# A change to a kernel

A Trainium2 kernel in raw Bass. Each change is traced through the code before it is run; then its result is given, and at the end why.

## The inputs

From the reference program:

~~~python
kernel_name = 'mk_xattn_ffn_d1_seqx_r8_f4d3d4'
~~~

The reference program's inputs, by name, type and shape:

~~~text
x: float32 [64, 64, 256]
ctx_512: float32 [64, 64, 64]
L0_xattn_Wq: float32 [2048, 256]
L0_xattn_w_kc_q: float32 [16, 128, 192]
L0_xattn_w_kc_kv: float32 [16, 128, 64]
L0_xattn_W_qr: float32 [16, 192, 64]
L0_xattn_W_kr: float32 [16, 64, 64]
L0_xattn_Wo: float32 [256, 2048]
L0_ffn_w1: float32 [1024, 256]
L0_ffn_w2: float32 [256, 1024]
~~~

## The kernel

This version passes the check below. Parts that the changes do not touch are left out, as marked.

~~~python
from contextlib import ExitStack
import numpy as np
import concourse.bass as bass
from concourse import mybir
F32 = mybir.dt.float32
F32R = mybir.dt.float32r
BF16 = mybir.dt.bfloat16
I32 = mybir.dt.int32
ALU = mybir.AluOpType
ACT = mybir.ActivationFunctionType
AX = mybir.AxisListType
P = 128
B, S, D = 64, 64, 256
L, DC = 64, 64
H, K = 16, 128
DCQ, R = 192, 64
F = 1024
HP = H // 2
KC = D // P
FC = F // P
NT = B * S // P
BB = 4
# ... lines 23 to 26 left out
EPS_LN = 1e-5
EPS_Q = 1e-5
EPS_N = 1e-12
# ... lines 30 to 35 left out
NEWTON = 3
RSQRT_OPS = 3 * NEWTON + 2
PRE = RSQRT_OPS + 5
KR = 8
# ... lines 40 to 45 stand in the diff
        place = [(nc.sbuf_base + 63) // 64 * 64]
        def sb(name, shape, dt, at=None):
            size = int(np.prod(shape[1:])) * (2 if dt == BF16 else 4)
            where = place[0] if at is None else at[0]
            assert where + size <= nc.sbuf_top, name
            t = nc.alloc_sbuf_tensor_at(name, list(shape), dt, offset=where)
            (place if at is None else at)[0] = where + (size + 63) // 64 * 64
            return t
        xs = sb("xs", [P, NT, D], F32)
        ah = sb("ah", [P, KC, H * DC], F32R)
        al = sb("al", [P, KC, H * DC], F32R)
        bh = sb("bh", [P, HP, D], F32R)
        bl = sb("bl", [P, HP, D], F32R)
        em = sb("em", [P, 2, P], F32R)
        ident = sb("ident", [P, P], F32)
        ones = sb("ones", [P, P], F32)
# ... lines 62 to 73 left out
        least, wfactor = [sb(n, [P, 4], F32) for n in ("least", "wfactor")]
        level = sb("level", [P, 4], F32)
# ... lines 76 to 80 left out
        at = [base]
        kvn = sb("kvn", [P, NT + 1, DC], F32, at)
        kvs = sb("kvs", [P, NT, DC], F32, at)
        kvt = sb("kvt", [P, KR, P], F32, at)
# ... lines 85 to 87 left out
        shift = sb("shift", [P, 2, 512], F32R, at)
        red = sb("red", [P, 2, P], F32, at)
        free = at[0]
        at = [free]
        qf = sb("qf", [P, 2, HP, TB], F32, at)
        pe32 = sb("pe32", [P, 2, 2, 512], F32, at)
        late = at[0]
# ... lines 95 to 107 left out
        ffn = at[0]
        g = sb("g", [P, GB, F], F32, at)
        tq = sb("tq", [P, F], F32, at)
        qb = sb("qb", [P, 2, F], BF16, at)
        qt = sb("qt", [P, 2, FC, P], BF16, at)
        wo_s = sb("wo_s", [P, H, D], F32, [late])
        at = [ffn]
        wkv_s = sb("wkv_s", [P, H, DC], F32, at)
# ... lines 116 to 134 stand in the diff
                hps[0][:, 0:512], hps[0][:, 512:1024], hps[1][:, 0:512], hps[1][:, 512:1024]]
# ... lines 136 to 146 stand in the diff
        names += """x_scale_steps x_scaled x_rounded hidden gelu_done g_squared g_maxima
            g_scale_steps norm_steps g_scaled g_rounded products outputs kvt_turned kvt_copied""".split()
        sem = {n: ctx.enter_context(nc.semaphore(n)) for n in names}
# ... lines 150 to 152 left out
        def rsqrt(e, v, y, t, done, n):
            def step(ins):
                nonlocal n
                n = n + 1
                ins.then_inc(done, 1)
                e.wait_ge(done, n)
# ... lines 159 to 165 left out
        XPARTS = [0, 4, 16, NT]
        XLOADS = [0, 4, 16, 24, NT]
        def statistics(dve, first, last):
            for t in range(first, last + 1):
                if t < last:
                    if t >= 4:
                        dve.wait_ge(sem["bn_means"], t - 3)
                    if t in XLOADS[:4]:
                        dve.wait_ge(sem[f"x_loaded{XLOADS.index(t)}"], 16)
                    dve.bn_stats(st6[:, t % 4, :], xs[:, t, :]).then_inc(sem["bn_stats"], 1)
                if t > first:
                    dve.wait_ge(sem["bn_stats"], t)
                    dve.bn_aggr(mv[:, t - 1, :], st6[:, (t - 1) % 4, :]).then_inc(sem["bn_means"], 1)
        def reciprocal_deviations(dve, part):
            c = slice(XPARTS[part], XPARTS[part + 1])
            n = part * (RSQRT_OPS + 2) + 1
            dve.wait_ge(sem["bn_means"], XPARTS[part + 1])
            dve.tensor_scalar(nw[0][:, c], mv[:, c, 1], EPS_LN, None, ALU.add).then_inc(sem["rstd_steps"], 1)
            dve.wait_ge(sem["rstd_steps"], n)
            rsqrt(dve, nw[0][:, c], rstd[:, c], nw[1][:, c], sem["rstd_steps"], n)
            dve.scalar_tensor_tensor(out=nmean[:, c], in0=mv[:, c, 0], scalar=-1.0, in1=rstd[:, c], op0=ALU.mult, op1=ALU.mult).then_inc(sem["rstd_steps"], 1)
        cos_t = cst[:, 0:DC]
        em_c = cst[:, 2 * DC:2 * DC + 2 * P]
        id_c = cst[:, 2 * DC + 2 * P:]
        hd = DC // 2
        def wide(t):
            return t.unsqueeze(1).to_broadcast([P, B // 2, t.shape[-1]])
# ... lines 193 to 220 left out
        def free_bank(pe, *use):
            n = USES.index(use)
            if n >= 2:
# ... lines 224 to 229 left out
                    pe.wait_ge(sem["gelu_done"], 2 * a + b[0] + 1)
                if kind == "k":
# ... lines 232 to 238 stand in the diff
                pool.wait_ge(sem["rstd_steps"], (XPARTS.index(t) + 1) * (RSQRT_OPS + 2))
            pool.tensor_scalar(xn[:, t % 2, :], xs[:, t, :], rstd[:, t:t + 1], nmean[:, t:t + 1], ALU.mult, ALU.add).then_inc(sem["x_normed"], 1)
        def x_hi(act, k):
            act.wait_ge(sem["xt_made"], k + 1)
            at_least(act, sem["queries"], 4 * (k - 1))
            act.activation(xh[:, k % 2, :, :], turn_bank("x", k).rearrange("p (c t) -> p c t", t=TB), ACT.Copy).then_inc(sem["xt_hi"], 1)
        def x_t(pe, k):
            pe.wait_ge(sem["x_normed"], 2 * k + 2)
            free_bank(pe, "x", k)
            for c in range(KC):
                for t in range(2):
                    m = pe.transpose(turn_bank("x", k)[:, c * TB + t * P:c * TB + (t + 1) * P], xn[:, t, c * P:(c + 1) * P], ident[:, :])
            m.then_inc(sem["xt_made"], 1)
        def x_lo(dve, k):
# ... lines 253 to 396 stand in the diff
                def shift_rows(u):
                    p = u % 2
                    sp.wait_ge(sem["row_maxima"], u + 1)
                    at_least(sp, sem["shifted"], 2 * (u - 1))
                    for gg in range(2):
                        sp.dma_start(shift[BB * gg:BB * gg + 2, p, :].bitcast(F32).rearrange("b (k s) -> b k s", s=32),
                                     nmax[:, p, 32 * gg:32 * gg + 32].bitcast(F32)).then_inc(sem[f"shift_rows{p}"], 16)
                def rinv_rows(u):
                    p = u % 2
                    sp.wait_ge(sem["rinv_steps"], 2 * u + 2)
                    at_least(sp, sem["rinv_spread"], 32 * (u - 1))
# ... lines 408 to 410 left out
                def rinv_spread(u):
                    p = u % 2
                    sp.wait_ge(sem[f"rinv_stored{p}"], 32 * (u // 2 + 1))
                    at_least(sp, sem["ctx_divided"], 2 * u)
                    for half in range(2):
                        rows = rinv_d[p, :, :, :].rearrange("b g n -> (b g) n")[half:4 - half:3 - 2 * half, :]
                        sp.dma_start(rb[64 * half:64 * half + 64, :, :], rows.partition_broadcast(64)).then_inc(sem["rinv_spread"], 16)
                def turn_x(t):
                    sp.wait_ge(sem["x_rounded"], t + 1)
                    at_least(sp, sem["hidden"], 2 * (t - 1))
                    sp.dma_start_transpose(xqt[:, t % 2, :, :], xq[:, t % 2, :]).then_inc(sem[f"xqt_turned{t % 2}"], 16)
                def turn_g(t):
                    sp.wait_ge(sem["g_rounded"], t + 1)
                    at_least(sp, sem["products"], t - 1)
                    sp.dma_start_transpose(qt[:, t % 2, :, :], qb[:, t % 2, :]).then_inc(sem[f"gqt_turned{t % 2}"], 16)
# ... lines 426 to 433 stand in the diff
                        turn_x(n - 5)
                    if n % 2 and tile(n - 10):
# ... lines 436 to 452 stand in the diff
                sp.wait_ge(sem["out_stored1"], 16 * (NT // 2))
            @block.gpsimd
            def _(pool):
                def ctx_lo(u, b):
                    pool.wait_ge(sem["ctx_hi"], 2 * u + b + 1)
                    at_least(pool, sem["projected"], u - 1)
                    pool.tensor_tensor(cl[:, u % 2, :, b * S:(b + 1) * S], cr[:, :, b * S:(b + 1) * S],
                                       ch[:, u % 2, :, b * S:(b + 1) * S].bitcast(F32), ALU.subtract).then_inc(sem["ctx_lo"], 1)
                def centre(t):
# ... lines 462 to 465 left out
                    pool.tensor_scalar(yc[:, t % YR, :], xs[:, t, :], -float(D), xsum[:, t:t + 1], ALU.mult, ALU.add).then_inc(sem["x_centred"], 1)
                def x_round(t):
                    pool.wait_ge(sem["x_scale_steps"], 2 * (t // 2 + 1))
                    at_least(pool, sem["x_rounded"], t)
                    pool.tensor_scalar(xa[:, :], yc[:, t % YR, :], c1[:, t:t + 1], MAGIC, ALU.mult, ALU.add).then_inc(sem["x_scaled"], 1)
                    pool.wait_ge(sem["x_scaled"], t + 1)
                    at_least(pool, sem[f"xqt_turned{t % 2}"], 16 * (t // 2))
                    pool.tensor_scalar(xq[:, t % 2, :], xa[:, :], 1.0, -MAGIC, ALU.mult, ALU.add).then_inc(sem["x_rounded"], 1)
                def g_round(t):
                    pool.wait_ge(sem["g_scale_steps"], 2 * (t // 2 + 1))
                    at_least(pool, sem["g_rounded"], t)
                    pool.tensor_scalar(tq[:, :], g[:, t % GB, :], c2[:, t:t + 1], MAGIC, ALU.mult, ALU.add).then_inc(sem["g_scaled"], 1)
                    pool.wait_ge(sem["g_scaled"], t + 1)
                    at_least(pool, sem[f"gqt_turned{t % 2}"], 16 * (t // 2))
                    pool.tensor_scalar(qb[:, t % 2, :], tq[:, :], 1.0, -MAGIC, ALU.mult, ALU.add).then_inc(sem["g_rounded"], 1)
                def ternary(k):
# ... lines 482 to 487 stand in the diff
                    if n % 2 == 0 and tile(n - 6):
                        x_round(n - 6)
# ... lines 490 to 497 left out
                    if n % 2 == 0 and tile(n + 4):
                        norm_x(pool, n + 4)
# ... lines 500 to 507 stand in the diff
                    act.wait_ge(sem["queries"], 4 * k + b + 1)
                    at_least(act, sem["scores"], 2 * (k - 1))
                    act.activation(qf[:, k % 2, 2 * b:2 * b + 2, :], turn_bank("q", k, b).rearrange("p (h t) -> p h t", t=TB), ACT.Copy).then_inc(sem["q_copied"], 1)
                def kvt_out(m):
                    act.wait_ge(sem["kvt_turned"], m)
                    at_least(act, sem["scores"], 4 * m - 3)
                    act.activation(kvt[:, 4 * m % KR:4 * m % KR + 4, :], turn_bank("k", m).rearrange("p (i c) -> p i c", c=P), ACT.Copy).then_inc(sem["kvt_copied"], 1)
# ... lines 515 to 519 left out
                def ctx_hi(u, b):
                    act.wait_ge(sem["ctx_divided"], 2 * u + b + 1)
                    at_least(act, sem["projected"], u - 1)
                    act.activation(ch[:, u % 2, :, b * S:(b + 1) * S], cr[:, :, b * S:(b + 1) * S], ACT.Copy).then_inc(sem["ctx_hi"], 1)
                def square_x(t):
# ... lines 525 to 527 left out
                    act.activation(sqj[:, 0:D], yc[:, t % YR, :], ACT.Square, scale=float(D) ** -0.5, accum_out=hscale(stat, t)).then_inc(sem["x_squared"], 1)
                def gelu(t, half):
                    act.wait_ge(sem["hidden"], 2 * t + half + 1)
                    if half == 0:
                        act.wait_ge(sem["norm_steps"], NORM_STEPS * (t // 2 + 1))
                        at_least(act, sem["g_scaled"], t - GB + 1)
                        at_least(act, sem["g_maxima"], t - GB + 1)
                        at_least(act, sem["g_squared"], t - GB + 1)
                    act.activation(g[:, t % GB, 512 * half:512 * half + 512], turn_bank("h", t, half), ACT.Gelu, scale=hscale(scl, t)).then_inc(sem["gelu_done"], 1)
                def square_g(t):
                    act.wait_ge(sem["gelu_done"], 2 * t + 2)
                    at_least(act, sem["g_squared"], t)
                    act.wait_ge(sem["x_squared"], min(t + 5, NT))
                    act.activation(sqj[:, :], g[:, t % GB, :], ACT.Square, scale=float(F) ** -0.5, accum_out=gscale(stat, t)).then_inc(sem["g_squared"], 1)
                def w_sum(k):
                    w, s = ((w1_s, "w1_loaded"), (w2_s, "w2_loaded"))[k]
                    act.wait_ge(sem[s], 16)
                    at_least(act, sem["w_abs_sums"], k)
                    act.activation(wabs_s[:, :], w[:, :, :].rearrange("p a n -> p (a n)"), ACT.Abs,
                                   accum_out=wabs[:, k:k + 1]).then_inc(sem["w_abs_sums"], 1)
# ... lines 548 to 553 stand in the diff
                        x_hi(act, 1)
                for n in range(LAST):
                    k, b = n // 2 + 1, 2 * (n % 2)
                    if n % 2 == 0 and tile(n - 7):
                        gelu(n - 7, 0)
                        gelu(n - 7, 1)
                        if tile(n):
                            act.activation(warm[:, n // 2:n // 2 + 1], ones[:, 0:1], ACT.Exp)
# ... lines 562 to 588 left out
            @block.tensor
            def _(pe):
                def kv_t(m):
                    free_bank(pe, "k", m)
                    for i in range(4):
# ... lines 594 to 599 stand in the diff
                    for j in range(2):
                        o = turn_bank("q", k, b)[:, j * TB:(j + 1) * TB]
                        cols = slice((2 * b + j) * P, (2 * b + j + 1) * P)
                        for c in range(KC):
                            pe.matmul(o, ah[:, c, cols], xh[:, k % 2, c, :], start=(c == 0), stop=False)
                            pe.matmul(o, ah[:, c, cols], xl[:, k % 2, c, :], start=False, stop=False)
                            m = pe.matmul(o, al[:, c, cols], xh[:, k % 2, c, :], start=False, stop=(c == KC - 1))
                    m.then_inc(sem["queries"], 1)
                def scores(u):
# ... lines 609 to 614 stand in the diff
                    for b in range(2):
                        cols = slice((u % 2) * P + b * S, (u % 2) * P + (b + 1) * S)
                        for gg in range(2):
                            src, dst = slice(64 * gg, 64 * gg + 64), slice(64 * (gg ^ b), 64 * (gg ^ b) + 64)
                            m = pe.matmul(SB[b][dst, :], kvt[src, (u - gg) % KR, b * L:(b + 1) * L], qf[src, k % 2, :, cols], start=True, stop=False, skip_group_check=True)
                    m.then_inc(sem["scores"], 1)
                def turned(u):
# ... lines 622 to 627 left out
                    if u == 3:
                        pe.wait_ge(sem["w_abs_sums"], 2)
                        pe.matmul(T[:, 2 * P:2 * P + 2], ones[:, :], wabs[:, :], start=True, stop=True).then_inc(sem["w_totals"], 1)
                    if u == 4:
                        pe.wait_ge(sem["w_mean_steps"], 3)
                    pe.transpose(T[:, 0:P], red[:, u % 2, :], ident[:, :]).then_inc(sem["red_turned"], 1)
                def shifts(u):
                    pe.wait_ge(sem[f"shift_rows{u % 2}"], 32 * (u // 2 + 1))
                    for b in range(2):
                        pe.matmul(SB[b], em[:, b, :], shift[:, u % 2, :], start=False, stop=True, skip_group_check=True).then_inc(sem["shifted"], 1)
# ... lines 638 to 657 left out
                def fold_out(q):
                    if q == 3:
                        pe.wait_ge(sem["b_lo_done"], 3)
                    for j in range(2):
                        for gg in range(2):
                            h = 2 * (2 * q + j) + gg
                            m = pe.matmul(FOLD[q][gg * DC:(gg + 1) * DC, j * D:(j + 1) * D], wkv_s[:, h, :], wo_s[:, h, :], start=True, stop=True,
                                          skip_group_check=True)
# ... lines 666 to 674 left out
                def down(t):
                    pe.wait_ge(sem[f"gqt_turned{t % 2}"], 16 * (t // 2 + 1))
                    pe.wait_ge(sem["residuals"], min(t + 8, NT))
                    if t == 0:
                        pe.wait_ge(sem["w_ternary"], 2)
                    at_least(pe, sem["outputs"], t)
# ... lines 681 to 686 stand in the diff
                        x_t(pe, 1)
                for n in range(LAST):
# ... lines 689 to 698 left out
                    if n == 3:
                        pe.wait_ge(sem["b_lo_done"], HP // 2)
# ... lines 701 to 721 left out
                    if tile(n - 1):
                        if n == 1:
                            pe.wait_ge(sem["b_lo_done"], 2)
                            pe.wait_ge(sem["kv_swapped"], 32)
# ... lines 726 to 730 left out
            @block.vector
            def _(dve):
                def quadrant_max(u, b):
# ... lines 734 to 740 stand in the diff
                    dve.wait_ge(sem["exp_done"], 2 * u + b + 1)
                    if b == 0:
                        at_least(dve, sem["red_turned"], u)
                    dve.tensor_reduce(red[:, (u + 1) % 2, 64 + 16 * b:80 + 16 * b], pe32[:, u % 2, b, :].rearrange("p (k s) -> p k s", s=32),
                                      AX.X, ALU.add, apply_transpose=True).then_inc(sem["quad_sums"], 1)
# ... lines 746 to 750 left out
                def row_sum(u):
                    hi = slice(64, 96)
                    dve.wait_ge(sem["red_turned"], u + 2)
                    dve.tensor_reduce(rs[hi, u % 2, :].rearrange("p (g s) -> p g s", s=32),
                                      T[hi, 0:P].rearrange("p (g a s) -> p g s a", g=2, a=2), AX.X, ALU.add).then_inc(sem["rinv_steps"], 1)
# ... lines 756 to 758 left out
                def divide(u, b):
# ... lines 760 to 763 left out
                    dve.tensor_tensor(cr[:, :, b * S:(b + 1) * S], CB[b].rearrange("p (h s) -> p h s", s=S),
                                      rb[:, b, :].rearrange("p (h s) -> p h s", s=S), ALU.mult).then_inc(sem["ctx_divided"], 1)
# ... lines 766 to 784 left out
                    dve.scalar_tensor_tensor(out=gm[:, c], in0=amax[:, p + 2, 2:4], scalar=FLOOR2, in1=level[:, 2:4], op0=ALU.max, op1=ALU.mult).then_inc(sem["g_scale_steps"], 1)
                    dve.wait_ge(sem["g_scale_steps"], 2 * p + 1)
                    dve.reciprocal(c2[:, c], gm[:, c]).then_inc(sem["g_scale_steps"], 1)
                def norms(j):
                    c = slice(2 if j >= NB else 0, 2 if j < 2 else 4)
                    v, r, t, m, s = fw[0][:, c], fw[1][:, c], fw[2][:, c], amax[:, j, c], scl[:, j, c]
                    done, n = sem["norm_steps"], NORM_STEPS * j
# ... lines 792 to 798 left out
                    dve.scalar_tensor_tensor(out=v, in0=stat[:, j, c], scalar=1.0, in1=least[:, c], op0=ALU.mult, op1=ALU.max).then_inc(done, 1)
                    dve.wait_ge(done, n + 1)
                    rsqrt(dve, v, r, t, done, n + 1)
                    dve.scalar_tensor_tensor(out=t, in0=r, scalar=1.0, in1=m, op0=ALU.mult, op1=ALU.mult).then_inc(done, 1)
                    dve.wait_ge(done, n + NORM_STEPS - 1)
                    dve.scalar_tensor_tensor(out=s, in0=t, scalar=EPS_Q, in1=wfactor[:, c], op0=ALU.max, op1=ALU.mult).then_inc(done, 1)
                def finish(t):
# ... lines 806 to 808 left out
                    dve.scalar_tensor_tensor(out=yo[:, t % 2, :], in0=O[:, D:2 * D], scalar=gscale(scl, t),
                                             in1=xs[:, t, :], op0=ALU.mult, op1=ALU.add).then_inc(sem["outputs"], 1)
                def w_means():
                    dve.wait_ge(sem["w_totals"], 1)
                    total = T[:, 2 * P:2 * P + 2]
                    dve.tensor_scalar(wmean[:, 0:2], total, 1.0 / (F * D), EPS_Q, ALU.mult, ALU.max).then_inc(sem["w_mean_steps"], 1)
                    for k in range(2):
                        dve.tensor_scalar(wfactor[:, 2 * k:2 * k + 2], total[:, k:k + 1].to_broadcast([P, 2]), 1.0 / (F * D * 127.0), EPS_Q / 127.0,
                                          ALU.mult, ALU.max).then_inc(sem["w_mean_steps"], 1)
# ... lines 818 to 820 left out
                def ternary(n):
                    k, w = n // 2, (w1_s, w2_s)[n // 2]
                    if n % 2 == 0:
                        dve.tensor_scalar(w[:, :, :], w[:, :, :], wscale[:, k:k + 1], 1.0, ALU.mult, ALU.min).then_inc(sem["w_rounded"], 1)
                    else:
                        dve.wait_ge(sem["w_rounded"], n)
                        dve.tensor_scalar(w[:, :, :], w[:, :, :], -1.0, MAGIC, ALU.max, ALU.add).then_inc(sem["w_rounded"], 1)
                def b_lo(q):
# ... lines 829 to 834 stand in the diff
                reciprocal_deviations(dve, 1)
                for n in range(LAST):
# ... lines 837 to 839 left out
                        quadrant_max(n, 1)
                    if tile(n - 4):
# ... lines 842 to 849 stand in the diff
                        row_sum(n - 1)
                    if tile(n - 2):
                        divide(n - 2, 0)
                        divide(n - 2, 1)
                    if n % 2 and k + 1 < NB:
                        x_lo(dve, k + 1)
# ... lines 856 to 859 left out
                    if n % 2 == 0 and tile(n - 8):
                        g_max(n - 8)
                        g_max(n - 7)
                        g_scale((n - 8) // 2)
                        if tile(n - 10):
# ... lines 865 to 872 stand in the diff
                    if tile(n - 10) and (n % 2 or not tile(n - 8)):
                        finish(n - 10)
                    if n == 0:
# ... lines 876 to 883 stand in the diff
    sin, cos = np.repeat(np.sin(a), 2, axis=-1), np.repeat(np.cos(a), 2, axis=-1)
    sin[:, :DC // 2] *= -1
    c = np.zeros((P, 2 * DC + 2 * BB * P + P), np.float32)
    c[:, 0:DC], c[:, DC:2 * DC] = np.tile(cos, (2, 1)), np.tile(sin, (2, 1))
    for b in range(BB):
        for gg in range(2):
            at = 2 * DC + b * P + gg * 64
# ... lines 891 to 921 left out
~~~

## The check

Each version is built for the chip and then run in the instruction-level simulator with its race detector on. The run must end, and the outputs must be finite and agree with the reference within bounds. A version can fail by a data race, a semaphore race, a deadlock, NaN or inf, wrong values, a read of memory that it has not written, or a refusal by the build. The simulator fills memory that was never written with NaN and refuses most reads of bytes that still belong to an earlier tile.

## Change 1, to the kernel above

~~~diff
--- before.py
+++ after.py
@@ -40,6 +40,7 @@
 YR = 4
 GB = 4
 LAST = NT + 10
+WARM = 10
 NORM_STEPS = RSQRT_OPS + 3
 def build(nc, x, kv, wq, wk_t, wqr, wkr_t, wkv, wo_t, w1_t, w2_t, consts, out):
     with ExitStack() as ctx:
@@ -116,19 +117,21 @@
         w1_s = sb("w1_s", [P, KC, F], F32, at)
         w2_s = sb("w2_s", [P, FC, D], F32, at)
         wabs_s = sb("wabs_s", [P, F * KC], F32, at)
-        at = [free]
-        wq_s = sb("wq_s", [P, H, D], F32, at)
+        wq_s = sb("wq_s", [P, H, D], F32, [free])
+        at_s = sb("at_s", [P, HP, D], F32, [free + 4 * H * D])
+        at = [late]
         wk_a = sb("wk_a", [P, H, K], F32, at)
         wk_b = sb("wk_b", [DCQ - P, H, K], F32, at)
-        wqr_a = sb("wqr_a", [P, H, R], F32, at)
         wqr_b = sb("wqr_b", [DCQ - P, H, R], F32, at)
         wkr_s = sb("wkr_s", [P, HP, DC], F32, at)
         t_s = sb("t_s", [P, HP, K], F32, at)
         d_s = sb("d_s", [P, 2, HP, DC], F32, at)
-        at_s = sb("at_s", [P, HP, D], F32, at)
+        cst = sb("cst", [P, 2 * DC + 3 * P], F32, at)
+        assert at[0] <= ffn
+        at = [ffn]
+        wqr_a = sb("wqr_a", [P, H, R], F32, at)
         kv_s = sb("kv_s", [P, B // 2, DC], F32, at)
         rot = sb("rot", [P, B // 2, DC], F32, at)
-        cst = sb("cst", [P, 2 * DC + 3 * P], F32, at)
         ps = [ctx.enter_context(nc.psum_tensor(f"ps{i}", [P, 512], F32)) for i in range(4)]
         hps = [ctx.enter_context(nc.psum_tensor(f"hps{i}", [P, 1024], F32)) for i in range(2)]
         bank = [ps[0][:, :], ps[1][:, :], ps[2][:, :], ps[3][:, :],
@@ -136,11 +139,11 @@
         QB, CB, SB, T, O = bank[0:2], bank[2:4], bank[4:6], bank[6], bank[7]
         rinv_d = nc.dram_tensor("rinv_d", [2, 2, 2, 512], F32, kind="Internal").ap()
         names = []
-        names += """qr_k_loaded0 qr_k_loaded1 kr_loaded wq_loaded0 wq_loaded1 kv_loaded consts_loaded x_loaded0 x_loaded1
+        names += """qr_loaded0 qr_loaded1 k_loaded0 k_loaded1 kr_loaded wq_loaded0 wq_loaded1 kv_loaded consts_loaded x_loaded0 x_loaded1
             x_loaded2 x_loaded3 wkv_loaded w1_loaded w2_loaded wo_loaded kv_swapped shift_rows0 shift_rows1 rinv_stored0 rinv_stored1
             rinv_spread xqt_turned0 xqt_turned1 gqt_turned0 gqt_turned1 out_stored0 out_stored1""".split()
-        names += """const_set eps_set t_made t_copied d_made d_copied at_made at_act at_dve a_made a_hi a_lo_done rope_steps rope_done kvt_made
-            kvt_act kvt_dve bn_stats bn_means rstd_steps""".split()
+        names += """const_set shift_zeroed eps_set t_made t_copied d_made d_copied at_made at_act at_dve a_made a_hi a_lo_done rope_steps rope_done kvt_made
+            kvt_copied_first bn_stats bn_means rstd_steps""".split()
         names += """b_made b_hi_done b_lo_done w_abs_sums w_totals w_mean_steps w_rounded w_ternary""".split()
         names += """x_normed xt_made xt_hi xt_lo queries q_copied scores quad_maxima red_turned row_maxima shifted exp_done
             quad_sums rinv_steps contexts ctx_divided ctx_hi ctx_lo projected residuals x_centred x_squared x_maxima""".split()
@@ -232,7 +235,7 @@
                     pe.wait_ge(sem["kvt_copied"], a)
         DB = [bank[4], bank[5], bank[0], bank[1]]
         AT = [bank[2], bank[3], bank[6], bank[7]]
-        AB = [bank[4], bank[5], bank[1], bank[2]]
+        AB = [bank[4], bank[5], bank[2], bank[3]]
         def norm_x(pool, t):
             at_least(pool, sem["xt_made"], t // 2)
             if t in XPARTS[1:3]:
@@ -253,144 +256,6 @@
             dve.wait_ge(sem["xt_hi"], k + 1)
             dve.tensor_tensor(xl[:, k % 2, :, :].rearrange("p c t -> p (c t)"), turn_bank("x", k),
                               xh[:, k % 2, :, :].bitcast(F32).rearrange("p c t -> p (c t)"), ALU.subtract).then_inc(sem["xt_lo"], 1)
-        with nc.Block() as block:
-            @block.sync
-            def _(sp):
-                sp.dma_start(cst[:, 0:2 * DC + 2 * P], consts[:, 0:2 * DC + 2 * P]).then_inc(sem["consts_loaded"], 16)
-                sp.dma_start(kv_s[:, :, :], kv).then_inc(sem["kv_loaded"], 16)
-                sp.dma_start(id_c, consts[:, 2 * DC + 2 * BB * P:]).then_inc(sem["consts_loaded"], 16)
-                sp.dma_start(xs[:, 0:XLOADS[1], :], x[:, 0:XLOADS[1], :]).then_inc(sem["x_loaded0"], 16)
-                sp.wait_ge(sem["rope_done"], 1)
-                sp.wait_ge(sem["wq_loaded1"], 16)
-                sp.dma_start(kvs[0:DC, :, :], kvn[DC:P, 0:NT, :]).then_inc(sem["kv_swapped"], 16)
-                sp.dma_start(kvs[DC:P, :, :], kvn[0:DC, 0:NT, :]).then_inc(sem["kv_swapped"], 16)
-            @block.gpsimd
-            def _(pool):
-                pool.memset(ones[:, :], 1.0).then_inc(sem["const_set"], 1)
-                for k, w in ((0, D), (1, F)):
-                    pool.memset(least[:, 2 * k:2 * k + 2], EPS_N ** 2 * (EPS_LN * D ** 2 if k == 0 else 1.0) / w).then_inc(sem["eps_set"], 1)
-                pool.memset(level[:, 0:2], -1.0 / 127.0).then_inc(sem["eps_set"], 1)
-                pool.memset(level[:, 2:4], 1.0 / 127.0).then_inc(sem["eps_set"], 1)
-                pool.memset(shift[:, :, :].bitcast(F32), 0.0).then_inc(sem["const_set"], 1)
-                pool.memset(red[:, :, :], 1.0).then_inc(sem["const_set"], 2)
-                pool.wait_ge(sem["rstd_steps"], RSQRT_OPS + 2)
-                for t in range(2):
-                    norm_x(pool, t)
-            @block.scalar
-            def _(act):
-                for hh in range(2):
-                    hs = slice(hh * H // 2, (hh + 1) * H // 2)
-                    done = sem[f"qr_k_loaded{hh}"]
-                    act.dma_start(wqr_a[:, hs, :], wqr[0:P, hs, :]).then_inc(done, 16)
-                    act.dma_start(wk_a[:, hs, :], wk_t[0:P, hs, :]).then_inc(done, 16)
-                    act.dma_start(wqr_b[:, hs, :], wqr[P:DCQ, hs, :]).then_inc(done, 16)
-                    act.dma_start(wk_b[:, hs, :], wk_t[P:DCQ, hs, :]).then_inc(done, 16)
-                for e in range(2):
-                    act.dma_start(wkr_s[R * e:R * e + R, :, :], wkr_t.rearrange("r (j e) d -> r j e d", e=2)[:, :, e, :]).then_inc(sem["kr_loaded"], 16)
-                for hh in range(2):
-                    hs = slice(hh * H // 2, (hh + 1) * H // 2)
-                    act.dma_start(wq_s[:, hs, :], wq[:, hs, :]).then_inc(sem[f"wq_loaded{hh}"], 16)
-                act.dma_start(xs[:, XLOADS[1]:XLOADS[2], :], x[:, XLOADS[1]:XLOADS[2], :]).then_inc(sem["x_loaded1"], 16)
-                for q in range(4):
-                    act.wait_ge(sem["t_made"], q + 1)
-                    for e in range(2):
-                        half = slice(R * e, R * e + R)
-                        act.activation(t_s[half, 2 * q:2 * q + 2, :], bank[q][half, :].rearrange("p (j e k) -> p j e k", e=2, k=K)[:, :, e, :],
-                                       ACT.Copy).then_inc(sem["t_copied"], 1)
-                for q in range(2):
-                    for e in range(2):
-                        act.wait_ge(sem["d_made"], 2 * q + e + 1)
-                        act.activation(d_s[:, e, 4 * q:4 * q + 4, :], DB[2 * q + e][:, 0:4 * DC].rearrange("p (j d) -> p j d", d=DC),
-                                       ACT.Copy).then_inc(sem["d_copied"], 1)
-                act.wait_ge(sem["kvt_made"], 1)
-                act.activation(kvt[:, 0:4, :], bank[6].rearrange("p (i c) -> p i c", c=P), ACT.Copy).then_inc(sem["kvt_act"], 1)
-                for q in (0, 2):
-                    act.wait_ge(sem["at_made"], q + 1)
-                    act.activation(at_s[:, 2 * q:2 * q + 2, :], AT[q].rearrange("p (j d) -> p j d", d=D), ACT.Copy).then_inc(sem["at_act"], 1)
-                for q in range(4):
-                    act.wait_ge(sem["a_made"], q + 1)
-                    act.activation(ah[:, q % 2, (q // 2) * 512:(q // 2 + 1) * 512], AB[q], ACT.Copy).then_inc(sem["a_hi"], 1)
-                    if q == 1:
-                        x_hi(act, 0)
-            @block.tensor
-            def _(pe):
-                for j in range(HP):
-                    if j % 4 == 0:
-                        pe.wait_ge(sem[f"qr_k_loaded{j // 4}"], 64)
-                    o = bank[j // 2][:, (j % 2) * 2 * K:(j % 2 + 1) * 2 * K]
-                    pair = slice(2 * j, 2 * j + 2)
-                    pe.matmul(o, wqr_a[:, pair, :].rearrange("p e r -> p (e r)"), wk_a[:, pair, :].rearrange("p e k -> p (e k)"), start=True, stop=False)
-                    m = pe.matmul(o, wqr_b[:, pair, :].rearrange("p e r -> p (e r)"), wk_b[:, pair, :].rearrange("p e k -> p (e k)"), start=False, stop=True)
-                    if j % 2:
-                        m.then_inc(sem["t_made"], 1)
-                pe.wait_ge(sem["kr_loaded"], 32)
-                for q in range(2):
-                    pe.wait_ge(sem["t_copied"], 4 * q + 4)
-                    for j in range(4):
-                        for e in range(2):
-                            half = slice(R * e, R * e + R)
-                            m = pe.matmul(DB[2 * q + e][:, j * DC:(j + 1) * DC], t_s[half, 4 * q + j, :], wkr_s[half, 4 * q + j, :],
-                                          start=True, stop=True, skip_group_check=True)
-                            if j == 3:
-                                m.then_inc(sem["d_made"], 1)
-                pe.wait_ge(sem["rope_done"], 2)
-                pe.wait_ge(sem["consts_loaded"], 32)
-                pe.wait_ge(sem["const_set"], 6)
-                for q in range(2):
-                    for i in range(4):
-                        u = 4 * q + i if 4 * q + i < KR - 1 else NT - 1
-                        m = pe.transpose(bank[6 + q][:, i * P:(i + 1) * P], kvn[:, u:u + 2, :].rearrange("p j d -> p (j d)"), ident[:, :])
-                    m.then_inc(sem["kvt_made"], 1)
-                for j in range(HP):
-                    if j % 4 == 0:
-                        pe.wait_ge(sem[f"wq_loaded{j // 4}"], 16)
-                        pe.wait_ge(sem["d_copied"], 2 * (j // 4) + 2)
-                    if j == 4:
-                        pe.wait_ge(sem["kvt_act"], 1)
-                    if j == 6:
-                        pe.wait_ge(sem["kvt_dve"], 1)
-                    for e in range(2):
-                        m = pe.matmul(AT[j // 2][DC * e:DC * e + DC, (j % 2) * D:(j % 2 + 1) * D], d_s[:, e, j, :], wq_s[:, 2 * j + e, :],
-                                      start=True, stop=True, skip_group_check=True)
-                    if j % 2:
-                        m.then_inc(sem["at_made"], 1)
-                for q in range(4):
-                    if q % 2 == 0:
-                        pe.wait_ge(sem["at_act"], q // 2 + 1)
-                        pe.wait_ge(sem["at_dve"], q // 2 + 1)
-                    for j in range(4):
-                        m = pe.transpose(AB[q][:, j * P:(j + 1) * P], at_s[:, 4 * (q // 2) + j, (q % 2) * P:(q % 2 + 1) * P], ident[:, :])
-                    m.then_inc(sem["a_made"], 1)
-                    if q == 1:
-                        x_t(pe, 0)
-            @block.vector
-            def _(dve):
-                def a_lo(q):
-                    dve.wait_ge(sem["a_hi"], q + 1)
-                    o = slice((q // 2) * 512, (q // 2 + 1) * 512)
-                    dve.tensor_tensor(al[:, q % 2, o], AB[q], ah[:, q % 2, o].bitcast(F32), ALU.subtract).then_inc(sem["a_lo_done"], 1)
-                dve.wait_ge(sem["consts_loaded"], 32)
-                dve.tensor_copy(ident[:, :], id_c).then_inc(sem["const_set"], 1)
-                dve.tensor_copy(em[:, :, :], em_c.rearrange("p (b c) -> p b c", c=P)).then_inc(sem["const_set"], 1)
-                dve.wait_ge(sem["kv_loaded"], 16)
-                dve.tensor_tensor(kvn[:, 0:NT, :], kv_s[:, :, :], wide(cos_t), ALU.mult).then_inc(sem["rope_steps"], 1)
-                dve.tensor_tensor(rot[:, :, 0:hd], kv_s[:, :, hd:DC], wide(cst[:, DC:DC + hd]), ALU.mult).then_inc(sem["rope_steps"], 1)
-                dve.tensor_tensor(rot[:, :, hd:DC], kv_s[:, :, 0:hd], wide(cst[:, DC + hd:2 * DC]), ALU.mult).then_inc(sem["rope_steps"], 1)
-                dve.wait_ge(sem["rope_steps"], 3)
-                dve.tensor_tensor(kvn[:, 0:NT, :], kvn[:, 0:NT, :], rot[:, :, :], ALU.add).then_inc(sem["rope_done"], 1)
-                dve.wait_ge(sem["rope_done"], 1)
-                dve.tensor_copy(kvn[:, NT, :], kvn[:, 0, :]).then_inc(sem["rope_done"], 1)
-                statistics(dve, 0, XPARTS[1])
-                reciprocal_deviations(dve, 0)
-                dve.wait_ge(sem["kvt_made"], 2)
-                dve.tensor_copy(kvt[:, 4:8, :], bank[7].rearrange("p (i c) -> p i c", c=P)).then_inc(sem["kvt_dve"], 1)
-                for q in (1, 3):
-                    dve.wait_ge(sem["at_made"], q + 1)
-                    dve.tensor_copy(at_s[:, 2 * q:2 * q + 2, :], AT[q].rearrange("p (j d) -> p j d", d=D)).then_inc(sem["at_dve"], 1)
-                for q in range(4):
-                    a_lo(q)
-                    if q == 1:
-                        x_lo(dve, 0)
         with nc.Block() as block:
             @block.sync
             def _(sp):
@@ -426,8 +291,22 @@
                 def store(t):
                     sp.wait_ge(sem["outputs"], t + 1)
                     sp.dma_start(out[:, t, :], yo[:, t % 2, :]).then_inc(sem[f"out_stored{t % 2}"], 16)
+                sp.dma_start(wqr_a[:, 0:HP, :], wqr[0:P, 0:HP, :]).then_inc(sem["qr_loaded0"], 16)
+                sp.dma_start(wqr_b[:, 0:HP, :], wqr[P:DCQ, 0:HP, :]).then_inc(sem["qr_loaded0"], 16)
+                sp.dma_start(cst[:, 0:2 * DC + 2 * P], consts[:, 0:2 * DC + 2 * P]).then_inc(sem["consts_loaded"], 16)
+                sp.dma_start(id_c, consts[:, 2 * DC + 2 * BB * P:]).then_inc(sem["consts_loaded"], 16)
+                sp.dma_start(xs[:, 0:XLOADS[1], :], x[:, 0:XLOADS[1], :]).then_inc(sem["x_loaded0"], 16)
+                sp.dma_start(kv_s[:, :, :], kv).then_inc(sem["kv_loaded"], 16)
+                sp.dma_start(wq_s[:, HP:H, :], wq[:, HP:H, :]).then_inc(sem["wq_loaded1"], 16)
+                sp.dma_start(xs[:, XLOADS[1]:XLOADS[2], :], x[:, XLOADS[1]:XLOADS[2], :]).then_inc(sem["x_loaded1"], 16)
+                sp.wait_ge(sem["t_made"], 2)
                 sp.dma_start(wkv_s[:, :, :], wkv).then_inc(sem["wkv_loaded"], 16)
                 sp.dma_start(wo_s[:, :, :], wo_t).then_inc(sem["wo_loaded"], 16)
+                sp.wait_ge(sem["rope_done"], 1)
+                sp.dma_start(kvs[0:DC, :, :], kvn[DC:P, 0:NT, :]).then_inc(sem["kv_swapped"], 16)
+                sp.dma_start(kvs[DC:P, :, :], kvn[0:DC, 0:NT, :]).then_inc(sem["kv_swapped"], 16)
+                sp.dma_start(w1_s[:, :, :], w1_t.rearrange("(a p) n -> p a n", p=P)).then_inc(sem["w1_loaded"], 16)
+                sp.dma_start(w2_s[:, :, :], w2_t.rearrange("(a p) n -> p a n", p=P)).then_inc(sem["w2_loaded"], 16)
                 for n in range(LAST + 1):
                     if n % 2 == 0 and tile(n - 6):
                         turn_x(n - 6)
@@ -436,17 +315,13 @@
                         turn_g(n - 10)
                     if tile(n):
                         shift_rows(n)
-                    if n == 0:
-                        sp.dma_start(w1_s[:, :, :], w1_t.rearrange("(a p) n -> p a n", p=P)).then_inc(sem["w1_loaded"], 16)
-                    if n == 1:
-                        sp.dma_start(w2_s[:, :, :], w2_t.rearrange("(a p) n -> p a n", p=P)).then_inc(sem["w2_loaded"], 16)
-                    if n in (2, 3):
-                        sp.dma_start(xs[:, XLOADS[n]:XLOADS[n + 1], :], x[:, XLOADS[n]:XLOADS[n + 1], :]).then_inc(sem[f"x_loaded{n}"], 16)
                     if n % 2 and tile(n - 9):
                         turn_g(n - 9)
                     if tile(n - 1):
                         rinv_rows(n - 1)
                         rinv_spread(n - 1)
+                    if n in (1, 2):
+                        sp.dma_start(xs[:, XLOADS[n + 1]:XLOADS[n + 2], :], x[:, XLOADS[n + 1]:XLOADS[n + 2], :]).then_inc(sem[f"x_loaded{n + 1}"], 16)
                     if tile(n - 11):
                         store(n - 11)
                 sp.wait_ge(sem["out_stored0"], 16 * (NT // 2))
@@ -482,6 +357,16 @@
                     pool.wait_ge(sem["w_rounded"], 2 * k + 2)
                     w, q = ((w1_s, w1q), (w2_s, w2q))[k]
                     pool.tensor_scalar(q[:, :, :], w[:, :, :], 1.0, -MAGIC, ALU.mult, ALU.add).then_inc(sem["w_ternary"], 1)
+                pool.memset(ones[:, :], 1.0).then_inc(sem["const_set"], 1)
+                for k, w in ((0, D), (1, F)):
+                    pool.memset(least[:, 2 * k:2 * k + 2], EPS_N ** 2 * (EPS_LN * D ** 2 if k == 0 else 1.0) / w).then_inc(sem["eps_set"], 1)
+                pool.memset(level[:, 0:2], -1.0 / 127.0).then_inc(sem["eps_set"], 1)
+                pool.memset(level[:, 2:4], 1.0 / 127.0).then_inc(sem["eps_set"], 1)
+                pool.memset(shift[:, :, :].bitcast(F32), 0.0).then_inc(sem["shift_zeroed"], 1)
+                pool.memset(red[:, :, :], 1.0).then_inc(sem["const_set"], 2)
+                pool.wait_ge(sem["rstd_steps"], RSQRT_OPS + 2)
+                for t in range(2):
+                    norm_x(pool, t)
                 for t in range(2, 4):
                     norm_x(pool, t)
                 for n in range(LAST):
@@ -500,8 +385,8 @@
                         norm_x(pool, n + 5)
                     if n % 2 == 0 and tile(n - 9):
                         g_round(n - 9)
-                    if n in (5, 7):
-                        ternary(n // 2 - 2)
+                    if n in (5, 9):
+                        ternary(n // 9)
             @block.scalar
             def _(act):
                 def q_out(k, b):
@@ -548,6 +433,34 @@
                 def b_hi(q):
                     act.wait_ge(sem["b_made"], q + 1)
                     act.activation(bh[:, 2 * q:2 * q + 2, :], FOLD[q].rearrange("p (h d) -> p h d", d=D), ACT.Copy).then_inc(sem["b_hi_done"], 1)
+                for hh in range(2):
+                    hs = slice(hh * HP, (hh + 1) * HP)
+                    if hh == 1:
+                        act.dma_start(wqr_a[:, hs, :], wqr[0:P, hs, :]).then_inc(sem["qr_loaded1"], 16)
+                        act.dma_start(wqr_b[:, hs, :], wqr[P:DCQ, hs, :]).then_inc(sem["qr_loaded1"], 16)
+                    act.dma_start(wk_a[:, hs, :], wk_t[0:P, hs, :]).then_inc(sem[f"k_loaded{hh}"], 16)
+                    act.dma_start(wk_b[:, hs, :], wk_t[P:DCQ, hs, :]).then_inc(sem[f"k_loaded{hh}"], 16)
+                for e in range(2):
+                    act.dma_start(wkr_s[R * e:R * e + R, :, :], wkr_t.rearrange("r (j e) d -> r j e d", e=2)[:, :, e, :]).then_inc(sem["kr_loaded"], 16)
+                act.dma_start(wq_s[:, 0:HP, :], wq[:, 0:HP, :]).then_inc(sem["wq_loaded0"], 16)
+                for q in range(2):
+                    act.wait_ge(sem["t_made"], q + 1)
+                    act.activation(t_s[:, 4 * q:4 * q + 4, :], bank[q].rearrange("p (j k) -> p j k", k=K), ACT.Copy).then_inc(sem["t_copied"], 1)
+                for q in range(2):
+                    for e in range(2):
+                        act.wait_ge(sem["d_made"], 2 * q + e + 1)
+                        act.activation(d_s[:, e, 4 * q:4 * q + 4, :], DB[2 * q + e][:, 0:4 * DC].rearrange("p (j d) -> p j d", d=DC),
+                                       ACT.Copy).then_inc(sem["d_copied"], 1)
+                for q in (0, 2):
+                    act.wait_ge(sem["at_made"], q + 1)
+                    act.activation(at_s[:, 2 * q:2 * q + 2, :], AT[q].rearrange("p (j d) -> p j d", d=D), ACT.Copy).then_inc(sem["at_act"], 1)
+                for q in range(4):
+                    act.wait_ge(sem["a_made"], q + 1)
+                    act.activation(ah[:, q % 2, (q // 2) * 512:(q // 2 + 1) * 512], AB[q], ACT.Copy).then_inc(sem["a_hi"], 1)
+                    if q == 1:
+                        x_hi(act, 0)
+                act.wait_ge(sem["kvt_made"], 1)
+                act.activation(kvt[:, 0:4, :], bank[6].rearrange("p (i c) -> p i c", c=P), ACT.Copy).then_inc(sem["kvt_copied_first"], 1)
                 for b in range(4):
                     q_out(0, b)
                     if b == 1:
@@ -594,6 +507,8 @@
                         ins = pe.transpose(turn_bank("k", m)[:, i * P:(i + 1) * P], kvn[:, 4 * m + i:4 * m + i + 2, :].rearrange("p j d -> p (j d)"), ident[:, :])
                     ins.then_inc(sem["kvt_turned"], 1)
                 def queries(k, b):
+                    if k == 0 and b % 2 == 0:
+                        pe.wait_ge(sem["a_lo_done"], b + 2)
                     if b == 0:
                         pe.wait_ge(sem["xt_lo"], k + 1)
                     free_bank(pe, "q", k, b)
@@ -609,6 +524,8 @@
                     k = u // 2
                     if u % 2 == 0:
                         pe.wait_ge(sem["q_copied"], 4 * k + 4)
+                    if u == 0:
+                        pe.wait_ge(sem["kvt_copied_first"], 2)
                     if u >= 3:
                         at_least(pe, sem["kvt_copied"], u // 4)
                     at_least(pe, sem["exp_done"], 2 * u)
@@ -681,6 +598,58 @@
                     for c in range(FC):
                         m = pe.matmul(O[:, D:2 * D], qt[:, t % 2, c, :], w2q[:, c, :], start=(c == 0), stop=(c == FC - 1))
                     m.then_inc(sem["products"], 1)
+                pe.wait_ge(sem["shift_zeroed"], 1)
+                for _ in range(WARM):
+                    pe.matmul(bank[7], shift[:, 0, 0:P], shift[:, 0, :], start=True, stop=True)
+                for j in range(HP):
+                    if j % 4 == 0:
+                        pe.wait_ge(sem[f"qr_loaded{j // 4}"], 32)
+                        pe.wait_ge(sem[f"k_loaded{j // 4}"], 32)
+                    for e in range(2):
+                        o = bank[j // 4][R * e:R * e + R, (j % 4) * K:(j % 4 + 1) * K]
+                        pe.matmul(o, wqr_a[:, 2 * j + e, :], wk_a[:, 2 * j + e, :], start=True, stop=False, skip_group_check=True)
+                    for e in range(2):
+                        o = bank[j // 4][R * e:R * e + R, (j % 4) * K:(j % 4 + 1) * K]
+                        m = pe.matmul(o, wqr_b[:, 2 * j + e, :], wk_b[:, 2 * j + e, :], start=False, stop=True, skip_group_check=True)
+                    if j % 4 == 3:
+                        m.then_inc(sem["t_made"], 1)
+                pe.wait_ge(sem["kr_loaded"], 32)
+                for q in range(2):
+                    pe.wait_ge(sem["t_copied"], q + 1)
+                    for j in range(4):
+                        for e in range(2):
+                            half = slice(R * e, R * e + R)
+                            m = pe.matmul(DB[2 * q + e][:, j * DC:(j + 1) * DC], t_s[half, 4 * q + j, :], wkr_s[half, 4 * q + j, :],
+                                          start=True, stop=True, skip_group_check=True)
+                            if j == 3:
+                                m.then_inc(sem["d_made"], 1)
+                for j in range(HP):
+                    if j % 4 == 0:
+                        pe.wait_ge(sem[f"wq_loaded{j // 4}"], 16)
+                        pe.wait_ge(sem["d_copied"], 2 * (j // 4) + 2)
+                    for e in range(2):
+                        m = pe.matmul(AT[j // 2][DC * e:DC * e + DC, (j % 2) * D:(j % 2 + 1) * D], d_s[:, e, j, :], wq_s[:, 2 * j + e, :],
+                                      start=True, stop=True, skip_group_check=True)
+                    if j % 2:
+                        m.then_inc(sem["at_made"], 1)
+                for q in range(4):
+                    if q == 0:
+                        pe.wait_ge(sem["consts_loaded"], 32)
+                        pe.wait_ge(sem["const_set"], 5)
+                    if q % 2 == 0:
+                        pe.wait_ge(sem["at_act"], q // 2 + 1)
+                        pe.wait_ge(sem["at_dve"], q // 2 + 1)
+                    for j in range(4):
+                        m = pe.transpose(AB[q][:, j * P:(j + 1) * P], at_s[:, 4 * (q // 2) + j, (q % 2) * P:(q % 2 + 1) * P], ident[:, :])
+                    m.then_inc(sem["a_made"], 1)
+                    if q == 1:
+                        x_t(pe, 0)
+                pe.wait_ge(sem["rope_done"], 2)
+                for q in range(2):
+                    for i in range(4):
+                        u = 4 * q + i if 4 * q + i < KR - 1 else NT - 1
+                        m = pe.transpose(bank[6 + q][:, i * P:(i + 1) * P], kvn[:, u:u + 2, :].rearrange("p j d -> p (j d)"), ident[:, :])
+                    m.then_inc(sem["kvt_made"], 1)
                 for b in range(4):
                     queries(0, b)
                     if b == 1:
@@ -734,7 +703,7 @@
                     if b == 0:
                         dve.wait_ge(sem["scores"], u + 1)
                         if u == 0:
-                            dve.wait_ge(sem["const_set"], 6)
+                            dve.wait_ge(sem["const_set"], 5)
                     dve.tensor_reduce(red[:, u % 2, 16 * b:16 * b + 16], SB[b].rearrange("p (k s) -> p k s", s=32), AX.X, ALU.max,
                                       apply_transpose=True).then_inc(sem["quad_maxima"], 1)
                 def quadrant_sum(u, b):
@@ -829,6 +798,32 @@
                     dve.wait_ge(sem["b_hi_done"], q + 1)
                     dve.tensor_tensor(bl[:, 2 * q:2 * q + 2, :].rearrange("p h d -> p (h d)"), FOLD[q],
                                       bh[:, 2 * q:2 * q + 2, :].bitcast(F32).rearrange("p h d -> p (h d)"), ALU.subtract).then_inc(sem["b_lo_done"], 1)
+                def a_lo(q):
+                    dve.wait_ge(sem["a_hi"], q + 1)
+                    o = slice((q // 2) * 512, (q // 2 + 1) * 512)
+                    dve.tensor_tensor(al[:, q % 2, o], AB[q], ah[:, q % 2, o].bitcast(F32), ALU.subtract).then_inc(sem["a_lo_done"], 1)
+                dve.wait_ge(sem["consts_loaded"], 32)
+                dve.tensor_copy(ident[:, :], id_c).then_inc(sem["const_set"], 1)
+                dve.tensor_copy(em[:, :, :], em_c.rearrange("p (b c) -> p b c", c=P)).then_inc(sem["const_set"], 1)
+                statistics(dve, 0, XPARTS[1])
+                reciprocal_deviations(dve, 0)
+                dve.wait_ge(sem["kv_loaded"], 16)
+                dve.tensor_tensor(kvn[:, 0:NT, :], kv_s[:, :, :], wide(cos_t), ALU.mult).then_inc(sem["rope_steps"], 1)
+                dve.tensor_tensor(rot[:, :, 0:hd], kv_s[:, :, hd:DC], wide(cst[:, DC:DC + hd]), ALU.mult).then_inc(sem["rope_steps"], 1)
+                dve.tensor_tensor(rot[:, :, hd:DC], kv_s[:, :, 0:hd], wide(cst[:, DC + hd:2 * DC]), ALU.mult).then_inc(sem["rope_steps"], 1)
+                dve.wait_ge(sem["rope_steps"], 3)
+                dve.tensor_tensor(kvn[:, 0:NT, :], kvn[:, 0:NT, :], rot[:, :, :], ALU.add).then_inc(sem["rope_done"], 1)
+                dve.wait_ge(sem["rope_done"], 1)
+                dve.tensor_copy(kvn[:, NT, :], kvn[:, 0, :]).then_inc(sem["rope_done"], 1)
+                for q in (1, 3):
+                    dve.wait_ge(sem["at_made"], q + 1)
+                    dve.tensor_copy(at_s[:, 2 * q:2 * q + 2, :], AT[q].rearrange("p (j d) -> p j d", d=D)).then_inc(sem["at_dve"], 1)
+                for q in range(4):
+                    a_lo(q)
+                    if q == 1:
+                        x_lo(dve, 0)
+                dve.wait_ge(sem["kvt_made"], 2)
+                dve.tensor_copy(kvt[:, 4:8, :], bank[7].rearrange("p (i c) -> p i c", c=P)).then_inc(sem["kvt_copied_first"], 1)
                 statistics(dve, XPARTS[1], 12)
                 x_lo(dve, 1)
                 statistics(dve, 12, XPARTS[2])
@@ -842,8 +837,15 @@
                         x_max(n - 4)
                     if n % 2 == 0 and 0 <= (n - 6) // 2 < NB + 2:
                         norms((n - 6) // 2)
-                    if n == 11:
+                    if n == 3:
+                        statistics(dve, XPARTS[2], 23)
+                    if n == 5:
+                        statistics(dve, 23, 30)
+                    if n == 7:
                         reciprocal_deviations(dve, 2)
+                    if n in (4, 9):
+                        ternary(2 * (n // 9))
+                        ternary(2 * (n // 9) + 1)
                     if tile(n):
                         row_max(n)
                     if tile(n - 1):
@@ -865,8 +867,6 @@
                             finish(n - 10)
                     if n == 3:
                         w_means()
-                    if 3 <= n < 7:
-                        ternary(n - 3)
                     if tile(n):
                         quadrant_sum(n, 0)
                         quadrant_sum(n, 1)
@@ -876,8 +876,8 @@
                         b_lo(0)
                     if n < 3:
                         b_lo(n + 1)
-                    if 3 <= n < 11:
-                        statistics(dve, XPARTS[2] + 2 * (n - 3), XPARTS[2] + 2 * (n - 2))
+                    if n == 6:
+                        statistics(dve, 30, NT)
 def _constants():
     inv = (1.0 / np.float32(10000.0) ** (np.arange(0, DC, 2, dtype=np.float32) / np.float32(DC))).astype(np.float32)
     a = np.arange(L, dtype=np.float32)[:, None] * inv[None, :]
~~~

### Trace

1. Hunks in order.
   - WARM added.
   - Prologue buffers re-placed: wq_s and at_s over qf/pe32; wk_a to cst in late..ffn; wqr_a, kv_s, rot from ffn.
   - Semaphores split (qr_loaded, k_loaded, shift_zeroed); kvt_act and kvt_dve merged into kvt_copied_first.
   - AB moved to banks 4, 5, 2, 3.
   - Separate prologue block removed; its sp, pool, act, pe and dve work goes into the main block.
   - w1/w2 loads issued earlier; x_loaded2/3 at n = 1, 2.
   - Pool `ternary` moves from n = 5, 7 to 5, 9; DVE `ternary` from 3..6 to 4 and 9.
   - const_set waits go to 5; extra waits in `queries` and `scores`.
   - Statistics regrouped.

2. Overlay from free. wq_s is 16*256*4 = 16384 bytes, and at_s starts at `free + 4 * H * D` = free+16384 for 8192 bytes. With TB = 2*P = 256, qf is 2*8*256*4 = 16384 and pe32 is 8192, so the two pairs coincide. Can `q_out` write qf while wq_s is read? It waits on `queries`, which follows all AT matmuls on the in-order PE. pe32 is written by exp after scores, later than the at_s transposes. Closed.

3. Overlay from late. wk_a and wk_b take 8192 each, exactly wo_s (16384). The wo_s load follows `sp.wait_ge(sem["t_made"], 2)`, the increment on the last T matmul. wqr_b 4096, wkr_s 2048, t_s 4096, d_s 4096 and cst 2048 bring the total to 32768, guarded by the assert. Other tenants of late..ffn are in left-out lines 95 to 107.

4. Overlay from ffn, part one. wqr_a is 0..4096, the bytes of wkv_s; its load also follows t_made 2. kv_s is 4096..12288 = w1_s, rot is 12288..20480 = w2_s. The w1/w2 loads follow `sp.wait_ge(sem["rope_done"], 1)`, an increment of the add that reads rot, after rope_steps 3 covered kv_s. Closed.

5. T matmuls. For j = 0, e = 0 writes partitions 0..63 and e = 1 writes 64..127 of bank 0, both start=True, then both stop matmuls. Does the second start clear the first partial sum? The Trainium skill's PSUM page gives the cleared zone as bank times written quadrants; these are different quadrants. The next j starts only after both groups close. t_made rises at j = 3 and 7, reaching 2. Both halves land where `t_s[half, ...]` reads them.

6. PSUM handover.
   - DB[2], DB[3] are banks 0, 1, after t_copied 2.
   - AT uses 2, 3, 6, 7; bank 7's warm matmuls are earlier PE work.
   - AB[0], AB[1] in 4, 5 follow d_copied 4; AB[2], AB[3] in 2, 3 follow at_act 2 and at_dve 2, which also frees 6, 7 for kvt transposes.
   - x_t(0) uses a turn bank after d_copied 4.
   - Scores into 4, 5 follow a_lo_done 4.
   - `scores(0)` waits kvt_copied_first 2, one increment from each copy.
   The FOLD bank list is left out.

7. Counts. const_set is ones 1, ident 1, em 1, red 2 = 5, matching. shift is covered by shift_zeroed before the warm matmuls read it. qr_loaded and k_loaded each get two DMAs, 32. x_loaded2 comes at sp n = 1 and x_loaded3 at n = 2. Ranges 0-4, 4-12, 12-16, 16-23, 23-30, 30-32 cover 32 tiles; `reciprocal_deviations(dve, 2)` at n = 7 follows n = 6's last group. DVE n = 3 needs sp n = 1, which needs row_sum(0) from DVE n = 1: no cycle.

8. The moved ternary. DVE now does `ternary(2)` and `ternary(3)` on w2_s at n = 9, and Pool reads w2_s at the end of its n = 9. Previously these were DVE n = 5, 6 and Pool n = 7. Does w2_s still own its bytes at n = 9? From ffn: wkv_s 0..4096, w1_s 4096..12288, w2_s 12288..20480, wabs_s 20480..28672. The other tenants are g 0..16384 (four slots of 4096), tq 16384..20480, qb 20480..24576 and qt 24576..28672. So g slot 3 is w2_s's first half and tq is its second half.

9. First write of tq. `g_round(0)` waits g_scale_steps 2 and then writes `tq[:, :]`. Those increments come from DVE n = 8: `g_scale((n - 8) // 2)`, one iteration before ternary(2). Pool's `g_round(n - 9)` at even n does t = 1 at n = 10; the even-t call is in left-out lines 490 to 497. Sp turns g(0) at n = 9 through `turn_g(n - 9)`, which waits g_rounded 1, consistent with a Pool call at n = 8 or 9, ahead of the ternary closing the n = 9 body. No printed wait in `g_round` names w_rounded or w_ternary. With that placement Pool writes tq while DVE may be reading and writing the same bytes as w2_s.

10. Would a Pool call at n = 10 rescue it? That orders tq after the Pool ternary, but g slot 3 remains. `gelu(3)` runs at Act n = 10 and writes 12288..16384. Its waits are hidden, norm_steps 2*NORM_STEPS (DVE norms(1), n = 8), and at_least values of 3-4+1 = 0. hidden for t = 3 needs the w1 weights and the rounded x of tile 3, whose even-numbered sibling is made at Pool n = 8. None of these shown waits names Pool's `w_ternary` 2, which ends the read of w2_s. `down(0)` does wait w_ternary 2, but no printed gelu wait depends on products.

11. Other places near it. w1_s is safe: ternary(0) on Pool is still n = 5, and `gelu(1)` follows hidden, whose matmuls read w1q. DVE ternary(0) and (1) at n = 4 follow w_means at n = 3. A deadlock by w_ternary 2 does not show: `down(0)` needs turn_g(0), issued after shift_rows(9), which follows DVE row_max(9), later in DVE's n = 9 than both ternaries.

12. Weighing. Prologue overlays and bank handovers close in the printed lines. The late w2 quantisation does not: w2_s shares bytes with tq and g slot 3, both refilled around iterations 8 to 10 with no printed wait tying them to it. The earliest meeting is Pool's g_round(0) write of tq against DVE's ternary(2) on w2_s. Values would also be corrupted, but unordered accesses come first. The forecast is a data race; the unseen Pool placement is the main uncertainty.

Verdict before the run: it fails with a data race (chance of passing: 12 in 100).

### Result

The version failed with a data race.

~~~text
RaceCondition: Single-core race (core 0)
READ(w2_s_114) without proper synchronization with prior op WRITE(tq_108) which is Pool instruction #56, but this READ is only synchronized with Pool instructions through #53.
Prior Instruction I-899 :  PL TensorScalarPtr wait:S[g_scale_steps]>=2 out=[dt.float32@tq_108_set:[[1024, 128], [1, 1024]]] in=[dt.float32@g_107_set:[[4096, 128], [1, 1024]], dt.float32@c2_73_set:[[32, 128], [1, 1]], 12582912] op0=AluOpType.mult reverse0=False op1=AluOpType.add reverse1=False apply_transpose=False is_tensor_scalar_addr=False is_scalar_tensor_tensor=False is_tensor_tensor_scan=False negate_second_output=False  update:S[g_scaled]++1
Current Instruction I-6588 : DVE TensorScalarPtr out=[dt.float32@w2_s_114_set:[[2048, 128], [1, 2048]]] in=[dt.float32@w2_s_114_set:[[2048, 128], [1, 2048]], dt.float32@wscale_83_set+1:[[2, 128], [1, 1]], 1] op0=AluOpType.mult reverse0=False op1=AluOpType.min reverse1=False apply_transpose=False is_tensor_scalar_addr=False is_scalar_tensor_tensor=False is_tensor_tensor_scan=False negate_second_output=False  update:S[w_rounded]++1
~~~

## Trying a fix

Steps 8 and 9 found it: Pool instruction #56 is `g_round(0)` writing `tq`, and the DVE read of `w2_s` with min is `ternary(2)` at n = 9. The w2 quantisation must finish before those bytes change tenant, on DVE and on Pool too, for `tq` and for g slot 3 in step 10.

~~~diff
--- before.py
+++ after.py
@@ -386,6 +386,6 @@
                     if n % 2 == 0 and tile(n - 9):
                         g_round(n - 9)
-                    if n in (5, 9):
-                        ternary(n // 9)
+                    if n in (5, 7):
+                        ternary(n // 7)
             @block.scalar
             def _(act):
@@ -844,7 +844,7 @@
                     if n == 7:
                         reciprocal_deviations(dve, 2)
-                    if n in (4, 9):
-                        ternary(2 * (n // 9))
-                        ternary(2 * (n // 9) + 1)
+                    if n in (4, 6):
+                        ternary(2 * (n // 6))
+                        ternary(2 * (n // 6) + 1)
                     if tile(n):
                         row_max(n)
~~~

DVE finishes w2_s at n = 6, and Pool waits for w_rounded 4 at n = 7, so Pool's later write of tq follows both. Rounded x of tile 3 likely comes after that Pool read too, which carries the order on to `gelu(3)`. Counts are unchanged, and `w_means` at n = 3 still comes first. The remaining risk is a second fault, in the left-out bank uses or in iterations that the race kept from being checked. Chance of passing: 86 in 100.

The patched version passed the check.

The run passed, so the race on `tq` is gone and no second fault showed; the patched version was not run on a chip. The patch cures the fault and gives up only the late slot of the w2 quantisation; the grouping by pairs stays. No run tested the Pool hunk alone. That tile 3's rounding comes after Pool's read of `w2_s` is likely, since its call is left out.

## Why change 1 failed

The deciding rule is that one buffer's last use must be ordered before the first write of the next tenant of its bytes. It comes from the code and the message. Before the change DVE finished `w2_s` at n = 6, ahead of its own `g_scale(0)` at n = 8, on which the write of `tq` waits. Pool read `w2_s` at n = 7, and Pool's own wait on x_scaled in `x_round(2)` at n = 8, met by a later Pool instruction's increment, orders that ahead of `g_round(0)` if that call stands after it at n = 8 or 9, as step 9 infers. A chip could be harmed too: weights not yet rounded can be overwritten by scaled activations (not run).

The trace in hindsight. The forecast of a data race was right. Steps 8 and 9 decided it, and both hold. Step 9 inferred the place of Pool's `g_round(0)` call, which is in left-out lines, from Sp's `turn_g(0)` at n = 9; the message settles that its write is not ordered against the DVE read. Step 10's second hazard, `gelu(3)` on g slot 3, is likely but not named by the message. In the patched version Pool's read moves to n = 7, likely ahead of the x rounding that `hidden` for tile 3 depends on. Step 2's TB and step 6's FOLD banks also rest on left-out lines.

To carry over. When work on a staged weight is moved to a later iteration, add up the bytes of every buffer laid over it and check that each engine's last access comes before the first write of the next tenant, through a wait or an explicit drain.
